# Semaphore clean-up across the gens-exponential squaring phase, the expert-token loads and the zero-count waits

A Trainium2 kernel in raw Bass, reviewed for correctness before it was run.

## The reference

~~~python
import numpy as np
import jax
import jax.numpy as jnp
def _softmax(x, axis=-1):
    return jax.nn.softmax(x, axis=axis)
def _gelu(x):
    return jax.nn.gelu(x, approximate=True)
def _silu(x):
    return jax.nn.silu(x)
def _sigmoid(x):
    return jax.nn.sigmoid(x)
def _layernorm(x, axis=-1, eps=1e-05):
    m = jnp.mean(x, axis=axis, keepdims=True)
    v = jnp.var(x, axis=axis, keepdims=True)
    return (x - m) / jnp.sqrt(v + eps)
def _scatter_add(tgt, idx, src, axis=0):
    return tgt.at[idx].add(src)
def _segment_sum(src, seg, n):
    return jax.ops.segment_sum(src, seg, n)
kernel_name = 'mk_early_fusion_embed_d1_tok_img1024_r4_daff3d'
def setup_inputs(seed: int=0):
    np.random.seed(seed)
    _w = jnp.asarray
    def _rec_inputs():
        import jax
        import jax.numpy as jnp
        _rk = jax.random.key(seed)
        x = -0.000348323 + 0.999952 * jax.random.normal(jax.random.fold_in(_rk, 1), (16, 3, 96, 96), jnp.float32)
        x_txt = jax.random.randint(jax.random.fold_in(_rk, 51), (16, 128), 0, 8000, jnp.int32)
        return (x, x_txt)
    x, x_txt = _rec_inputs()
    def _L0_tok_setup():
        import jax, jax.numpy as jnp
        import numpy as np
        from jax import lax
        PATCH = 16
        key = jax.random.key(seed)
        k1, k2 = jax.random.split(key)
        B, C, IMG, HID = (32, 3, 96, 256)
        inputs = jax.random.normal(k1, (B, C, IMG, IMG), dtype=jnp.float32)
        flat = C * PATCH * PATCH
        W = jax.random.normal(k2, (flat, HID), dtype=jnp.float32) / np.sqrt(flat)
        return {'inputs': inputs, 'W': W}
    _L0_tok_all = _L0_tok_setup()
    _L0_tok_in = {k: v for k, v in _L0_tok_all.items() if k in ('W',)}
    del _L0_tok_all
    def _L0_txt_setup():
        import jax, jax.numpy as jnp
        import numpy as np
        NUM_VOCAB = 8000
        NUM_HIDDEN = 256
        W_INIT_STDEV = 0.02
        key = jax.random.key(seed)
        k_w, k_x = jax.random.split(key)
        w = jax.random.normal(k_w, (NUM_VOCAB, NUM_HIDDEN), dtype=jnp.float32) * W_INIT_STDEV
        x = jax.random.randint(k_x, (8, 512), 0, NUM_VOCAB, dtype=jnp.int64)
        return {'x': x, 'num_ctx': 0, 'w': w}
    _L0_txt_all = _L0_txt_setup()
    _L0_txt_in = {k: v for k, v in _L0_txt_all.items() if k in ('w',)}
    del _L0_txt_all
    def _L0_attn_setup():
        import jax, jax.numpy as jnp
        import numpy as np
        from math import sqrt
        N_HEAD = 16
        W_SCALE = 0.02
        def _reference_tuple_inner(x, W_dq, W_uq, W_dkv, W_uk, W_uv, W_o):
            B, T, C = x.shape
            nh = N_HEAD
            hs = C // nh
            n_kvl = W_dkv.shape[0]
            k_eff = (W_dq.T @ W_uq.T @ W_uk).reshape(nh, hs, n_kvl)
            v_eff = jnp.transpose((W_uv.T @ W_o.T).reshape(n_kvl, nh, hs), (1, 0, 2))
            c_kv = x @ W_dkv.T
            q = x @ W_dq.T @ W_uq.T
            q = q.reshape(B, T, nh, hs)
            q_lat = jnp.einsum('bqhd,hdl->bhql', q, k_eff)
            attn = jnp.einsum('bhql,bkl->bhqk', q_lat, c_kv) / sqrt(hs)
            causal = jnp.tril(jnp.ones((T, T), dtype=bool))
            attn = jnp.where(causal[None, None], attn, -jnp.inf)
            attn = jax.nn.softmax(attn, axis=-1)
            y_lat = jnp.einsum('bhqk,bkl->bhql', attn, c_kv)
            y = jnp.einsum('bhql,hld->bqhd', y_lat, v_eff).reshape(B, T, C)
            return (y, c_kv)
        key = jax.random.key(seed)
        ks = jax.random.split(key, 7)
        B, T, C = (2, 512, 256)
        QL, KVL = (128, 128)
        return {'x': jax.random.normal(ks[0], (B, T, C), dtype=jnp.float32), 'W_dq': jax.random.normal(ks[1], (QL, C), dtype=jnp.float32) * W_SCALE, 'W_uq': jax.random.normal(ks[2], (C, QL), dtype=jnp.float32) * W_SCALE, 'W_dkv': jax.random.normal(ks[3], (KVL, C), dtype=jnp.float32) * W_SCALE, 'W_uk': jax.random.normal(ks[4], (C, KVL), dtype=jnp.float32) * W_SCALE, 'W_uv': jax.random.normal(ks[5], (C, KVL), dtype=jnp.float32) * W_SCALE, 'W_o': jax.random.normal(ks[6], (C, C), dtype=jnp.float32) * W_SCALE}
    _L0_attn_all = _L0_attn_setup()
    _L0_attn_in = {k: v for k, v in _L0_attn_all.items() if k in ('W_dq', 'W_uq', 'W_dkv', 'W_uk', 'W_uv', 'W_o')}
    del _L0_attn_all
    def _L0_ffn_setup():
        import jax, jax.numpy as jnp
        import numpy as np
        from jax.scipy.linalg import expm
        B, S, D, E, K, NROT = (2, 512, 256, 8, 2, 3)
        EPS = 1e-05
        def _gelu(x):
            return jax.nn.gelu(x, approximate=False)
        def _forward(x, ln_gamma, ln_beta, abel_w, abel_b, moe_gate_w, moe_gate_b, ew1, eb1, ew2, eb2, gens, gc_w, gc_b):
            residual = x
            mu = jnp.mean(x, axis=-1, keepdims=True)
            var = jnp.mean((x - mu) ** 2, axis=-1, keepdims=True)
            xn = (x - mu) * jax.lax.rsqrt(var + EPS) * ln_gamma + ln_beta
            abel_out = _gelu(xn @ abel_w + abel_b)
            logits = xn @ moe_gate_w + moe_gate_b
            topw, topi = jax.lax.top_k(logits, K)
            topw = jax.nn.softmax(topw, axis=-1)
            w_dense = jnp.sum(jax.nn.one_hot(topi, E, dtype=xn.dtype) * topw[..., None], axis=-2)
            h = _gelu(jnp.einsum('bsd,edh->ebsh', xn, ew1) + eb1[:, None, None, :])
            eo = jnp.einsum('ebsh,ehd->ebsd', h, ew2) + eb2[:, None, None, :]
            moe_out = jnp.einsum('ebsd,bse->bsd', eo, w_dense)
            for i in range(NROT):
                moe_out = moe_out @ expm(gens[i])
            combined = jnp.concatenate([abel_out, moe_out], axis=-1)
            gate = jax.nn.sigmoid(combined @ gc_w + gc_b)
            mixed = abel_out * (1.0 - gate) + moe_out * gate
            return residual + mixed
        key = jax.random.key(seed)
        ks = jax.random.split(key, 16)
        sc = 0.02
        x = jax.random.normal(ks[0], (B, S, D), jnp.float32)
        ln_gamma = 1.0 + sc * jax.random.normal(ks[1], (D,), jnp.float32)
        ln_beta = sc * jax.random.normal(ks[2], (D,), jnp.float32)
        abel_w = sc * jax.random.normal(ks[3], (D, D), jnp.float32)
        abel_b = sc * jax.random.normal(ks[4], (D,), jnp.float32)
        moe_gate_w = sc * jax.random.normal(ks[5], (D, E), jnp.float32)
        moe_gate_b = sc * jax.random.normal(ks[6], (E,), jnp.float32)
        ew1 = sc * jax.random.normal(ks[7], (E, D, 2 * D), jnp.float32)
        eb1 = sc * jax.random.normal(ks[8], (E, 2 * D), jnp.float32)
        ew2 = sc * jax.random.normal(ks[9], (E, 2 * D, D), jnp.float32)
        eb2 = sc * jax.random.normal(ks[10], (E, D), jnp.float32)
        g = sc * jax.random.normal(ks[11], (NROT, D, D), jnp.float32)
        gens = 0.5 * (g - jnp.swapaxes(g, -1, -2))
        gc_w = sc * jax.random.normal(ks[12], (2 * D, 1), jnp.float32)
        gc_b = sc * jax.random.normal(ks[13], (1,), jnp.float32)
        return dict(x=x, ln_gamma=ln_gamma, ln_beta=ln_beta, abel_w=abel_w, abel_b=abel_b, moe_gate_w=moe_gate_w, moe_gate_b=moe_gate_b, ew1=ew1, eb1=eb1, ew2=ew2, eb2=eb2, gens=gens, gc_w=gc_w, gc_b=gc_b)
    _L0_ffn_all = _L0_ffn_setup()
    _L0_ffn_in = {k: v for k, v in _L0_ffn_all.items() if k in ('ln_gamma', 'ln_beta', 'abel_w', 'abel_b', 'moe_gate_w', 'moe_gate_b', 'ew1', 'eb1', 'ew2', 'eb2', 'gens', 'gc_w', 'gc_b')}
    del _L0_ffn_all
    return {'x': x, 'x_txt': x_txt, 'L0_tok_W': _L0_tok_in['W'], 'L0_txt_w': _L0_txt_in['w'], 'L0_attn_W_dq': _L0_attn_in['W_dq'], 'L0_attn_W_uq': _L0_attn_in['W_uq'], 'L0_attn_W_dkv': _L0_attn_in['W_dkv'], 'L0_attn_W_uk': _L0_attn_in['W_uk'], 'L0_attn_W_uv': _L0_attn_in['W_uv'], 'L0_attn_W_o': _L0_attn_in['W_o'], 'L0_ffn_ln_gamma': _L0_ffn_in['ln_gamma'], 'L0_ffn_ln_beta': _L0_ffn_in['ln_beta'], 'L0_ffn_abel_w': _L0_ffn_in['abel_w'], 'L0_ffn_abel_b': _L0_ffn_in['abel_b'], 'L0_ffn_moe_gate_w': _L0_ffn_in['moe_gate_w'], 'L0_ffn_moe_gate_b': _L0_ffn_in['moe_gate_b'], 'L0_ffn_ew1': _L0_ffn_in['ew1'], 'L0_ffn_eb1': _L0_ffn_in['eb1'], 'L0_ffn_ew2': _L0_ffn_in['ew2'], 'L0_ffn_eb2': _L0_ffn_in['eb2'], 'L0_ffn_gens': _L0_ffn_in['gens'], 'L0_ffn_gc_w': _L0_ffn_in['gc_w'], 'L0_ffn_gc_b': _L0_ffn_in['gc_b']}
def reference(x, x_txt, L0_tok_W, L0_txt_w, L0_attn_W_dq, L0_attn_W_uq, L0_attn_W_dkv, L0_attn_W_uk, L0_attn_W_uv, L0_attn_W_o, L0_ffn_ln_gamma, L0_ffn_ln_beta, L0_ffn_abel_w, L0_ffn_abel_b, L0_ffn_moe_gate_w, L0_ffn_moe_gate_b, L0_ffn_ew1, L0_ffn_eb1, L0_ffn_ew2, L0_ffn_eb2, L0_ffn_gens, L0_ffn_gc_w, L0_ffn_gc_b):
    import jax
    import jax.numpy as jnp
    def _L0_tok_ref(inputs, W):
        import jax, jax.numpy as jnp
        import numpy as np
        from jax import lax
        PATCH = 16
        B, C, H, Wimg = inputs.shape
        patches = lax.conv_general_dilated_patches(inputs, filter_shape=[PATCH, PATCH], window_strides=[PATCH, PATCH], padding='VALID', dimension_numbers=('NCHW', 'HWIO', 'NCHW'))
        patches = patches.reshape(B, -1, C * PATCH * PATCH)
        return jnp.einsum('bnf,fh->bnh', patches, W)
    def _L0_txt_ref(x, num_ctx, w):
        import jax, jax.numpy as jnp
        import numpy as np
        NUM_VOCAB = 8000
        NUM_HIDDEN = 256
        W_INIT_STDEV = 0.02
        num_vocab, num_hidden = w.shape
        if num_ctx > 0:
            x_flat = jnp.reshape(x, (-1, num_hidden))
            logits = jnp.einsum('th,vh->tv', x_flat, w)
            return jnp.reshape(logits, (-1, num_ctx, num_vocab))
        else:
            bs = x.shape[0]
            x_flat = jnp.reshape(x, (-1,))
            emb = jnp.take(w, x_flat, axis=0)
            return jnp.reshape(emb, (bs, -1, num_hidden))
    def _L0_attn_ref(x, W_dq, W_uq, W_dkv, W_uk, W_uv, W_o):
        import jax, jax.numpy as jnp
        import numpy as np
        from math import sqrt
        N_HEAD = 16
        W_SCALE = 0.02
        def _reference_tuple_inner(x, W_dq, W_uq, W_dkv, W_uk, W_uv, W_o):
            B, T, C = x.shape
            nh = N_HEAD
            hs = C // nh
            n_kvl = W_dkv.shape[0]
            k_eff = (W_dq.T @ W_uq.T @ W_uk).reshape(nh, hs, n_kvl)
            v_eff = jnp.transpose((W_uv.T @ W_o.T).reshape(n_kvl, nh, hs), (1, 0, 2))
            c_kv = x @ W_dkv.T
            q = x @ W_dq.T @ W_uq.T
            q = q.reshape(B, T, nh, hs)
            q_lat = jnp.einsum('bqhd,hdl->bhql', q, k_eff)
            attn = jnp.einsum('bhql,bkl->bhqk', q_lat, c_kv) / sqrt(hs)
            causal = jnp.tril(jnp.ones((T, T), dtype=bool))
            attn = jnp.where(causal[None, None], attn, -jnp.inf)
            attn = jax.nn.softmax(attn, axis=-1)
            y_lat = jnp.einsum('bhqk,bkl->bhql', attn, c_kv)
            y = jnp.einsum('bhql,hld->bqhd', y_lat, v_eff).reshape(B, T, C)
            return (y, c_kv)
        return _reference_tuple_inner(x, W_dq, W_uq, W_dkv, W_uk, W_uv, W_o)[0]
    def _L0_ffn_ref(x, ln_gamma, ln_beta, abel_w, abel_b, moe_gate_w, moe_gate_b, ew1, eb1, ew2, eb2, gens, gc_w, gc_b):
        import jax, jax.numpy as jnp
        import numpy as np
        from jax.scipy.linalg import expm
        B, S, D, E, K, NROT = (2, 512, 256, 8, 2, 3)
        EPS = 1e-05
        def _gelu(x):
            return jax.nn.gelu(x, approximate=False)
        def _forward(x, ln_gamma, ln_beta, abel_w, abel_b, moe_gate_w, moe_gate_b, ew1, eb1, ew2, eb2, gens, gc_w, gc_b):
            residual = x
            mu = jnp.mean(x, axis=-1, keepdims=True)
            var = jnp.mean((x - mu) ** 2, axis=-1, keepdims=True)
            xn = (x - mu) * jax.lax.rsqrt(var + EPS) * ln_gamma + ln_beta
            abel_out = _gelu(xn @ abel_w + abel_b)
            logits = xn @ moe_gate_w + moe_gate_b
            topw, topi = jax.lax.top_k(logits, K)
            topw = jax.nn.softmax(topw, axis=-1)
            w_dense = jnp.sum(jax.nn.one_hot(topi, E, dtype=xn.dtype) * topw[..., None], axis=-2)
            h = _gelu(jnp.einsum('bsd,edh->ebsh', xn, ew1) + eb1[:, None, None, :])
            eo = jnp.einsum('ebsh,ehd->ebsd', h, ew2) + eb2[:, None, None, :]
            moe_out = jnp.einsum('ebsd,bse->bsd', eo, w_dense)
            for i in range(NROT):
                moe_out = moe_out @ expm(gens[i])
            combined = jnp.concatenate([abel_out, moe_out], axis=-1)
            gate = jax.nn.sigmoid(combined @ gc_w + gc_b)
            mixed = abel_out * (1.0 - gate) + moe_out * gate
            return residual + mixed
        return _forward(x, ln_gamma, ln_beta, abel_w, abel_b, moe_gate_w, moe_gate_b, ew1, eb1, ew2, eb2, gens, gc_w, gc_b)
    h = _L0_tok_ref(x, L0_tok_W)
    h = jnp.concatenate([h, _L0_txt_ref(x_txt, 0, L0_txt_w)], axis=1)
    h = h + _L0_attn_ref(_layernorm(h, axis=-1), L0_attn_W_dq, L0_attn_W_uq, L0_attn_W_dkv, L0_attn_W_uk, L0_attn_W_uv, L0_attn_W_o)
    h = h + _L0_ffn_ref(_layernorm(h, axis=-1), L0_ffn_ln_gamma, L0_ffn_ln_beta, L0_ffn_abel_w, L0_ffn_abel_b, L0_ffn_moe_gate_w, L0_ffn_moe_gate_b, L0_ffn_ew1, L0_ffn_eb1, L0_ffn_ew2, L0_ffn_eb2, L0_ffn_gens, L0_ffn_gc_w, L0_ffn_gc_b)
    return h
_drawn_inputs = setup_inputs
def setup_inputs(seed=0):
    import zlib
    import numpy as np
    out = dict(_drawn_inputs(seed))
    spreads = {}
    factors = {'L0_attn_W_dq': 8.0,
     'L0_attn_W_uq': 8.0,
     'L0_attn_W_uk': 8.0,
     'L0_ffn_ln_gamma': 8.0,
     'L0_ffn_ln_beta': 8.0,
     'L0_ffn_abel_b': 8.0,
     'L0_ffn_moe_gate_w': 2.844,
     'L0_ffn_moe_gate_b': 8.0,
     'L0_ffn_eb1': 8.0,
     'L0_ffn_eb2': 8.0,
     'L0_ffn_gens': 6.369,
     'L0_ffn_gc_w': 8.0}
    for name, (base, spread) in spreads.items():
        noise = np.random.default_rng([zlib.crc32(name.encode()), seed]).standard_normal(out[name].shape)
        drawn = base * np.exp(spread * noise) if base else spread * noise
        out[name] = jnp.asarray(drawn.astype(out[name].dtype))
    for name, factor in factors.items():
        out[name] = (out[name] * factor).astype(out[name].dtype)
    return out
~~~

## The kernel before

This version passed the check below.

Parts that the change does not touch are left out, as marked.

~~~python
from contextlib import ExitStack
import concourse.bass as bass
from concourse import mybir
F32 = mybir.dt.float32
BF16 = mybir.dt.bfloat16
I32 = mybir.dt.int32
ACT = mybir.ActivationFunctionType
ALU = mybir.AluOpType
AX = mybir.AxisListType.X
RMAX = bass.bass_isa.ReduceOp.max
NB, NPATCH, NTXT = 16, 36, 128
NQ = NPATCH + NTXT
PAIRS = NB // 2
TP = 2 * NQ
PROWS = 2 * NPATCH
ROWS = (128, 128, PROWS)
TILES = 3 * PAIRS
D = 256
FC = 768 // 128
HEADS, HD = 16, 16
VW = HD + 1
VROW = HEADS * VW + 16
E, HID = 8, 512
SLOT_TILES = (2 * NB * NQ + E * 127) // 128
EPS = 1e-5
TERMS = 6
FACT = [1.0]
for _k in range(1, TERMS + 1):
    FACT.append(FACT[-1] * _k)
class Chain:
    def __init__(self, eng, sem):
        self.eng, self.sem, self.base, self.n = eng, sem, 0, 0
    def __call__(self, ins):
        ins.then_inc(self.sem, 1)
        self.n += 1
        self.eng.wait_ge(self.sem, self.base + self.n)
    def loop(self, base):
        self.base, self.n = base, 0
def early_fusion_program(nc, ins, out):
    ctx = ExitStack()
    with ctx:
        def sb(name, shape, dt=F32):
            return ctx.enter_context(nc.sbuf_tensor(name, shape, dt))
        def sem(name):
            return ctx.enter_context(nc.semaphore(name))
# ... lines 46 to 57 left out
        R = sb("R", [128, 2, D])
        AW = 29504
# ... lines 60 to 102 left out
        X = take(3 * 2 * D).rearrange("p (g k n) -> p g k n", g=3, k=2)
        XT = take(3 * 2 * D).rearrange("p (g k n) -> p g k n", g=3, k=2)
        EX = take(3 * 2 * D).rearrange("p (g k n) -> p g k n", g=3, k=2)
        EXT = take(3 * 2 * D).rearrange("p (g k n) -> p g k n", g=3, k=2)
# ... lines 107 to 115 left out
        G = [take(TILES * D).rearrange("p (t d) -> p t d", t=TILES) for _ in range(2)]
# ... lines 117 to 134 left out
        valid = sb("valid", [128, TILES])
        slot0 = sb("slot0", [128, SLOT_TILES])
        tri = sb("tri", [128, 128])
        ones = sb("ones", [128, 128])
        TE = [128, TILES, E]
# ... lines 140 to 144 left out
        slots = [sb(f"slots{k}", [128, TILES], I32) for k in range(2)]
        cmp = sb("cmp", [128, SLOT_TILES, E - 1])
        exf = sb("exf", [128, SLOT_TILES])
        exi = sb("exi", [128, SLOT_TILES], I32)
        rows = sb("rows", [128, 8])
        expo = sb("expo", [128, 4], I32)
        zg = sb("zg", [128, 8])
        ps = ctx.enter_context(nc.psum_tensor("ps", [128, 8, 512], F32))
        xg = nc.dram_tensor("xg", (SLOT_TILES * 128, D), F32, kind="Internal").ap()
        eod = nc.dram_tensor("eod", (SLOT_TILES * 128, D), F32, kind="Internal").ap()
        names = """ld_attn ld_ids ld_gens ld_ffn ld_exp ld_route gath0 gath pads
            prep_mm prep_cp cleared ones_set
            emb_mm emb_cp emb_tr emb_ev ln1_var ln1_rs x_ready x_tr xT_cp lat_mm lat_cp
            q_mm q_cp k_mm k_cp v_mm v_cp
            scores shifted probs p_tr pt_txt pt_patch pv yt
            y_tr y_ev ln2_var ln2_rs x2_ready ln3_var ln3_rs x3_ready xn_ready xn_tr xnT_cp ag_mm ag_ev
            h_res xn_kept
            dve_step act_step pool_step
            norm_part norm_all scale_ready x_scaled hr_mm hr_ev e_tr eT_cp sq_mm sq_ev sqT_mm sqT_cp fin_ready
            rmul rmul_ev
            rt_m rt_mm rt_ev slots_ready gap_ready gates sent
            tok_ld0 tok_ld1 tok_tr tokT_cp up_mm up_ev gelu hid_tr hidT_cp down_mm eo_ready eo_st0 eo_st1
            abel_done back0 back1 back2 mix m_tr mT_cp mr_mm mr_ev z_ready z_exp res_ready out_st0 out_st1 zdone""".split()
        S = {n: sem(n) for n in names}
        s = type("Sems", (), S)
        block = ctx.enter_context(nc.Block())
        def tile3(t3, expr, u):
            return t3[0:ROWS[u], bass.ds(3 * expr + u, 1), :].rearrange("p a d -> p (a d)")
        def pair_loop(eng, body):
            body(0, 0, True, False)
            with eng.Fori(0, (PAIRS - 2) // 2) as i:
                for u in range(2):
                    body(2 * i + (1 + u), (1 + u) % 2, False, False)
            body(PAIRS - 1, (PAIRS - 1) % 2, False, True)
        @block.sync
        def _(sp):
            sp.dma_start(ids[:], ins["ids"]).then_inc(s.ld_ids, 16)
            sp.dma_start(ident[:], ins["ident"]).then_inc(s.ld_attn, 16)
            sp.dma_start(patches, ins["patches"].rearrange("(c p) n -> p c n", p=128)).then_inc(s.ld_attn, 16)
            sp.dma_start(wtok, ins["wtok"].rearrange("(c p) n -> p c n", p=128)).then_inc(s.ld_attn, 16)
            for dst, name in ((p_uq, "uq"), (p_uk, "uk"), (p_uv, "uv"), (p_o, "o_t"), (wdq, "dq_t"),
                              (wdkv, "dkv_t"), (wag, "ag")):
                sp.dma_start(dst, ins[name].rearrange("(c p) n -> p c n", p=128)).then_inc(s.ld_attn, 16)
            for dst, name in ((p_dq, "dq_pad"), (wuq, "uq_pad"), (identb[:], "identb"), (maskb[:], "maskb")):
                sp.dma_start(dst, ins[name]).then_inc(s.ld_attn, 16)
            for dst, name in ((gam, "gamma"), (bet, "beta"), (agb, "ag_b"), (gcw, "gc_w"), (gcb, "gc_b")):
                sp.dma_start(dst[:], ins[name].partition_broadcast(128)).then_inc(s.ld_ffn, 16)
            for dst, name in ((valid, "valid"), (tri, "tri"), (em8, "em8"), (slot0, "slot0")):
                sp.dma_start(dst[:], ins[name]).then_inc(s.ld_route, 16)
            sp.wait_ge(s.cleared, 1)
            zero = xn_all[:, :, :]
            for c in range(SLOT_TILES // TILES):
                sp.dma_start(xg[c * TILES * 128:(c + 1) * TILES * 128, :].rearrange("(t p) d -> p t d", p=128),
                             zero).then_inc(s.pads, 16)
            sp.wait_ge(s.ag_ev, PAIRS)
            sp.wait_ge(s.xn_kept, PAIRS)
            sp.dma_start(X, ins["gens"].rearrange("g (k p) n -> p g k n", p=128)).then_inc(s.ld_gens, 16)
            sp.dma_start(XT, ins["gens_t"].rearrange("g (k p) n -> p g k n", p=128)).then_inc(s.ld_gens, 16)
            for e in range(E):
                sp.dma_start(w1[:, e, :].rearrange("p (k n) -> p k n", k=2),
                             ins["ew1"][e].rearrange("(k p) n -> p k n", p=128)).then_inc(s.ld_exp, 16)
                sp.dma_start(w2[:, e, :].rearrange("p (k n) -> p k n", k=4),
                             ins["ew2"][e].rearrange("(k p) n -> p k n", p=128)).then_inc(s.ld_exp, 16)
            sp.dma_start(eb1.rearrange("p e n -> p (e n)"),
                         ins["eb1"].rearrange("e n -> (e n)").partition_broadcast(128)).then_inc(s.ld_exp, 16)
            sp.dma_start(eb2.rearrange("p e n -> p (e n)"),
                         ins["eb2"].rearrange("e n -> (e n)").partition_broadcast(128)).then_inc(s.ld_exp, 16)
            sp.wait_ge(s.sent, 16 * 2 * TILES)
            sp.wait_ge(s.fin_ready, 2)
            with sp.Fori(0, SLOT_TILES // 2) as i:
                for p, ld in ((0, s.tok_ld0), (1, s.tok_ld1)):
                    t = 2 * i + p
                    sp.wait_ge(s.tok_tr, t - 1 if p else t)
                    sp.dma_start(tok[p], xg[bass.ds(t * 128, 128), :]).then_inc(ld, 16)
            with sp.Fori(0, PAIRS // 2) as i:
                for p, st in ((0, s.out_st0), (1, s.out_st1)):
                    j = 2 * i + p
                    sp.wait_ge(s.res_ready, j + 1)
                    for u in range(2):
                        b = 2 * j + u
                        sp.dma_start(out[bass.ds(b, 1), NPATCH:NQ, :].rearrange("b n d -> (b n) d"),
                                     res[p][:, u, :]).then_inc(st, 16)
                        sp.dma_start(out[bass.ds(b, 1), 0:NPATCH, :].rearrange("b n d -> (b n) d"),
                                     res[p][NPATCH * u:NPATCH * (u + 1), 2, :]).then_inc(st, 16)
            sp.wait_ge(s.out_st0, 64 * PAIRS // 2)
            sp.wait_ge(s.out_st1, 64 * PAIRS // 2)
        @block.gpsimd
        def _(pool):
# ... lines 233 to 235 left out
            for b in range(NB):
                pool.indirect_dma_start(
                    out=h_all[:, 3 * (b // 2) + b % 2, :], out_offset=None, in_=ins["txt_w"],
                    in_offset=bass.IndirectOffsetOnAxis(ap=ids[:, b:b + 1], axis=0),
                ).then_inc(s.gath0 if b < 2 else s.gath, 16)
            pool.memset(pre_all[:], 0.0)
            pool.memset(mv[:], 1.0)
# ... lines 243 to 249 left out
            pool.wait_ge(s.ld_ffn, 80)
            pool.wait_ge(s.pads, 16 * (SLOT_TILES // TILES))
            def finish_rows(c):
                pool.wait_ge(s.x2_ready, c + 1)
# ... lines 254 to 267 left out
            with pool.Fori(0, PAIRS) as c:
                step.loop(c)
                finish_rows(c)
            pool.wait_ge(s.norm_part, 1)
            pool.partition_all_reduce(rows[:, 7:8], rows[:, 6:7], 128, RMAX).then_inc(s.norm_all, 1)
            pool.wait_ge(s.slots_ready, 1)
            for t in range(TILES):
                n = ROWS[t % 3]
                for k in range(2):
                    pool.indirect_dma_start(
                        out=xg, out_offset=bass.IndirectOffsetOnAxis(ap=slots[k][0:n, t:t + 1], axis=0),
                        in_=xn_all[0:n, t, :], in_offset=None).then_inc(s.sent, 16)
            pool.wait_ge(s.eo_st0, 16 * SLOT_TILES // 2)
            pool.wait_ge(s.eo_st1, 16 * SLOT_TILES // 2)
            pool.wait_ge(s.down_mm, SLOT_TILES)
            for t in range(TILES):
                n = ROWS[t % 3]
# ... lines 285 to 290 left out
        def _(pe):
# ... lines 292 to 333 left out
                    last = pe.matmul(ps[:, 4 + g, 0:TP], ket[:, g * 128:(g + 1) * 128], lat[:, 1, :],
                                     start=True, stop=True)
                    if g % 2:
                        last.then_inc(s.k_mm, 1)
                pe.wait_ge(s.k_cp, 2 * a + 1)
                for b in range(2):
                    at = b * NQ
                    pe.matmul(ps[:, 4, b * D:(b + 1) * D], lat[:, 1, at + NPATCH:at + NQ], ve, start=True, stop=True)
                    last = pe.matmul(ps[0:NPATCH, 5, b * D:(b + 1) * D], lat[:, 1, at:at + NPATCH], ve,
                                     start=True, stop=True)
                last.then_inc(s.v_mm, 1)
            def score(n, p, b, half):
                pe.wait_ge(s.shifted, n)
                for i in range(4):
                    pe.matmul(ps[:, i, 0:2 * NQ + 2 * NPATCH], identb[:], maskb[:], start=True, stop=False,
                              skip_group_check=True)
                at = b * NQ
                for gg in range(2):
                    g = 2 * half + gg
                    for i in range(4):
                        r = slice(32 * i, 32 * i + 32)
                        pe.matmul(ps[:, i, gg * NQ:(gg + 1) * NQ], qT[p][r, g, at + NPATCH:at + NQ],
                                  kT[p][r, g, at:at + NQ], start=False, stop=True, skip_group_check=True)
                for gg in range(2):
                    g = 2 * half + gg
# ... lines 359 to 387 left out
                    for g in range(4):
                        last = pe.transpose(ps[0:ROWS[u], 4 + u, g * 128:(g + 1) * 128],
                                            yTs[p][:, g, at:at + ROWS[u]], ident[:])
                last.then_inc(s.y_tr, 1)
            def turn_xn(c):
                pe.wait_ge(s.xn_ready, c + 1)
                for k in range(2):
                    for u, at in ((2, 0), (0, PROWS), (1, PROWS + 128)):
                        n = ROWS[u]
                        last = pe.transpose(ps[:, 6 + k, at:at + n], xnw[0:n, u, k * 128:(k + 1) * 128],
                                            ident[0:n, 0:n])
                last.then_inc(s.xn_tr, 1)
            def abel_and_gate(c, first_free):
                pe.wait_ge(s.xnT_cp, c + 1)
                for u, at, bank in ((0, PROWS, 6), (1, PROWS + 128, 7), (2, 0, 5)):
                    n = ROWS[u]
                    last = acc(ps[0:n, bank, 0:D + E], [(xnT[:, k, at:at + n], wag[:, k, :]) for k in range(2)])
                last.then_inc(s.ag_mm, 1)
            def round_(j, k, par, first, last):
                n = 4 * j + k
                a = j + 1
                c = j - 1
                no_prev = first and k == 0
                q = 2 * n - 2
                prev_par = par if k else 1 - par
                pb, ph = ((k - 1) % 4) // 2, (k - 1) % 2
                rp = (k + 1) % 2
                if not no_prev:
                    pe.wait_ge(s.probs, n)
                    if not (first and k == 1):
                        pe.wait_ge(s.pt_txt, q)
                        pe.wait_ge(s.pt_patch, q)
# ... lines 420 to 422 left out
                    pe.wait_ge(s.pt_patch, q + 1)
                if k == 0 and not last:
                    embed(a)
                if k == 1 and not first:
                    turn_y(c, 1 - par)
                if k == 2 and not last:
                    turn_x(a)
                if k == 3:
                    if not last:
                        latents(a)
                    if not first:
                        turn_xn(c)
                    if not last:
                        if not first:
                            pe.wait_ge(s.xnT_cp, c + 1)
                        queries_keys_values(a)
                        pe.wait_ge(s.k_cp, 2 * a + 2)
                        pe.wait_ge(s.v_cp, a + 1)
                    if not first:
                        abel_and_gate(c, None)
                if not no_prev:
                    if k == 0 and not last:
                        pe.wait_ge(s.emb_ev, a + 1)
                    if k == 1 and not first:
                        pe.wait_ge(s.y_ev, c + 1)
                    if k == 2 and not last:
                        pe.wait_ge(s.xT_cp, a + 1)
                    if k == 3 and not first:
                        pe.wait_ge(s.ag_ev, c + 1)
                    turn_probs(q + 1, 1, rp)
                score(n, par, k // 2, k % 2)
                if not no_prev:
# ... lines 455 to 465 left out
            pair_loop(pe, pair)
            n = 4 * PAIRS
            q = 2 * n - 2
            lp = (PAIRS - 1) % 2
            pe.wait_ge(s.probs, n)
            pe.wait_ge(s.yt, q)
            for gp in range(2):
                pe.wait_ge(s.pt_txt, q + gp)
                pe.wait_ge(s.pt_patch, q + gp)
                turn_probs(q + gp, gp, 1)
                weigh_values(q + gp, gp, lp, 1, 2 + gp)
            pe.wait_ge(s.yt, q + 2)
            turn_y(PAIRS - 1, lp)
            turn_xn(PAIRS - 1)
            pe.wait_ge(s.y_ev, PAIRS)
            abel_and_gate(PAIRS - 1, None)
            pe.wait_ge(s.ag_ev, PAIRS)
            def product(bank, lhsT, rhs):
                for m in range(2):
                    last = acc(ps[:, bank, m * D:(m + 1) * D],
                               [(lhsT[:, k, m * 128:(m + 1) * 128], rhs[:, k, :]) for k in range(2)])
                return last
            def turn(bank, src):
                for a in range(2):
                    for b in range(2):
                        last = pe.transpose(ps[:, bank, a * D + b * 128:a * D + (b + 1) * 128],
                                            src[:, b, a * 128:(a + 1) * 128], ident[:])
                return last
            pe.wait_ge(s.rt_m, 1)
            ms = msum[:, :, :].rearrange("p t e -> p (t e)")
            pe.matmul(ps[:, 6, 0:TILES * E], tri[:], ms, start=True, stop=True)
            pe.matmul(ps[:, 7, 0:TILES * E], ones[:], ms, start=True, stop=True).then_inc(s.rt_mm, 1)
            pe.wait_ge(s.x_scaled, 1)
            for d in range(TERMS - 1):
                for g in range(3):
                    if d:
                        pe.wait_ge(s.hr_ev, 3 * (d - 1) + g + 1)
                    product(g, XT[:, g], EX[:, g]).then_inc(s.hr_mm, 1)
            for g in range(3):
                pe.wait_ge(s.hr_ev, 3 * (TERMS - 2) + g + 1)
                turn(3 + g, EX[:, g]).then_inc(s.e_tr, 1)
            pe.wait_ge(s.eT_cp, 3)
            squarings = pe.value_load(expo[0:1, 1:2], min_val=1, max_val=126)
            with pe.Fori(0, squarings) as i:
                for g in range(3):
                    pe.wait_ge(s.sqT_cp, 3 * i)
                    product(g, EXT[:, g], EX[:, g]).then_inc(s.sq_mm, 1)
                for g in range(3):
                    pe.wait_ge(s.sq_ev, 3 * i + g + 1)
                    turn(3 + g, EX[:, g]).then_inc(s.sqT_mm, 1)
            pe.wait_ge(s.fin_ready, 1)
            product(0, EXT[:, 1], EX[:, 2]).then_inc(s.rmul, 1)
            pe.wait_ge(s.rmul_ev, 1)
            product(1, EXT[:, 0], EX[:, 1]).then_inc(s.rmul, 1)
            pe.wait_ge(s.ld_exp, 16 * (2 * E + 2))
            pe.wait_ge(s.fin_ready, 2)
            def in_tile(ldcount, t, p):
                pe.wait_ge((s.tok_ld0, s.tok_ld1)[p], ldcount)
                pe.wait_ge(s.tokT_cp, t)
                for c in range(2):
                    last = pe.transpose(ps[:, 0, c * 128:(c + 1) * 128], tok[p][:, c * 128:(c + 1) * 128], ident[:])
                last.then_inc(s.tok_tr, 1)
            def up(t, p):
                e = pe.value_load(exi[0:1, bass.ds(t, 1)], min_val=0, max_val=E - 1)
                pe.wait_ge(s.tokT_cp, t + 1)
                if not (isinstance(t, int) and t < 2):
                    pe.wait_ge(s.up_ev, t - 1)
                for k in range(2):
                    w = w1[:, bass.ds(e, 1), k * HID:(k + 1) * HID].rearrange("p a n -> p (a n)")
                    last = pe.matmul(ps[:, 1 + p, :], tokT[p][:, k, :], w, start=(k == 0), stop=(k == 1))
                last.then_inc(s.up_mm, 1)
                return e
            def turn_hid(t, p):
                pe.wait_ge(s.gelu, t + 1)
                pe.wait_ge(s.hidT_cp, t)
                for c in range(4):
                    last = pe.transpose(ps[:, 3, c * 128:(c + 1) * 128], hid[p][:, c * 128:(c + 1) * 128], ident[:])
                last.then_inc(s.hid_tr, 1)
            def down(t, p, peeled):
                e = pe.value_load(exi[0:1, bass.ds(t, 1)], min_val=0, max_val=E - 1)
                pe.wait_ge(s.hidT_cp, t + 1)
                if not peeled:
                    pe.wait_ge(s.eo_ready, t - 1)
                for k in range(4):
                    w = w2[:, bass.ds(e, 1), k * D:(k + 1) * D].rearrange("p a n -> p (a n)")
                    last = pe.matmul(ps[:, 4 + p, 0:D], hidT[p][:, k, :], w, start=(k == 0), stop=(k == 3))
                last.then_inc(s.down_mm, 1)
# ... lines 553 to 562 left out
            down(1, 1, True)
            with pe.Fori(0, SLOT_TILES // 2 - 2) as i:
                for p in range(2):
                    t = 2 * i + (2 + p)
# ... lines 567 to 569 left out
                    down(t, p, False)
            t = SLOT_TILES - 2
            up(t + 1, 1)
            turn_hid(t, 0)
# ... lines 574 to 599 left out
        def _(act):
            step = Chain(act, s.act_step)
            act.preload_act_table_set("natural_log_exp_and_others")
            def copy(o, i_):
                return act.activation(o, i_, ACT.Copy)
            def norm_scale(var_ready, rs_ready, a, ch):
# ... lines 606 to 608 left out
            def embed(a):
                act.wait_ge(s.emb_mm, a + 1)
                copy(embT, ps[:, 4, 0:2 * PROWS].rearrange("p (c n) -> p c n", c=2)).then_inc(s.emb_cp, 1)
            def x_out(a):
                act.wait_ge(s.x_tr, a + 1)
# ... lines 614 to 618 left out
            def lat_out(a):
                act.wait_ge(s.lat_mm, a + 1)
                copy(lat, ps[:, 4:6, 0:TP]).then_inc(s.lat_cp, 1)
            def q_out(a, p):
                for half in range(2):
                    act.wait_ge(s.q_mm, 2 * a + half + 1)
                    copy(qT[p][:, 2 * half:2 * half + 2, :], ps[:, 4 + 2 * half:6 + 2 * half, 0:TP]).then_inc(s.q_cp, 1)
            def v_out(a, p):
                act.wait_ge(s.v_mm, a + 1)
# ... lines 628 to 631 left out
            def probs(n, rp):
                act.wait_ge(s.shifted, n + 1)
                act.activation(Pt[rp], Pt[rp], ACT.Exp, scale=0.25)
                act.activation(Pp[rp], Pp[rp], ACT.Exp, scale=0.25).then_inc(s.probs, 1)
            def pt_out(q, gp):
                act.wait_ge(s.p_tr, q + 1)
                copy(PTt[gp], ps[:, 4, :].rearrange("p (i n) -> p i n", i=4)).then_inc(s.pt_txt, 1)
            def y_out(q, gp, p, b, g):
                act.wait_ge(s.pv, q + 1)
# ... lines 641 to 650 left out
            def round_(j, k, par, first, last):
# ... lines 652 to 657 left out
                if k == 0 and not last:
                    embed(a)
                    norm_scale(s.ln1_var, s.ln1_rs, a, step)
                if k == 1 and not first:
                    norm_scale(s.ln2_var, s.ln2_rs, c, step)
                if k == 2:
# ... lines 664 to 667 left out
                if k == 3:
                    if not last:
                        lat_out(a)
                    if not first:
                        act.wait_ge(s.xn_tr, c + 1)
                        copy(xnT, ps[:, 6:8, 0:TP]).then_inc(s.xnT_cp, 1)
                    if not last:
                        q_out(a, 1 - par)
# ... lines 676 to 682 left out
            def pair(j, par, first, last):
                if first:
                    step.loop(1)
                elif last:
                    step.loop(3 * (PAIRS - 1) - 1)
                else:
                    step.loop(3 * j - 1)
                for k in range(4):
                    round_(j, k, par, first, last)
                assert step.n == (1 if first else 2 if last else 3)
            pair_loop(act, pair)
            n = 4 * PAIRS
            q = 2 * n - 2
            for gp in range(2):
                pt_out(q + gp, gp)
                y_out(q + gp, gp, (PAIRS - 1) % 2, 1, 2 + gp)
            c = PAIRS - 1
            norm_scale(s.ln2_var, s.ln2_rs, c, step)
            norm_scale(s.ln3_var, s.ln3_rs, c, step)
            act.wait_ge(s.xn_tr, c + 1)
            copy(xnT, ps[:, 6:8, 0:TP]).then_inc(s.xnT_cp, 1)
            act.wait_ge(s.gap_ready, 1)
            act.activation(wt2[:], m2[:], ACT.Exp).then_inc(s.gates, 1)
            for g in range(3):
                act.wait_ge(s.e_tr, g + 1)
                copy(EXT[:, g], ps[:, 3 + g, :].rearrange("p (k n) -> p k n", k=2)).then_inc(s.eT_cp, 1)
            squarings = act.value_load(expo[0:1, 1:2], min_val=1, max_val=126) if hasattr(act, "value_load") else None
            with act.Fori(0, squarings) as i:
                for g in range(3):
                    act.wait_ge(s.sqT_mm, 3 * i + g + 1)
                    copy(EXT[:, g], ps[:, 3 + g, :].rearrange("p (k n) -> p k n", k=2)).then_inc(s.sqT_cp, 1)
            act.wait_ge(s.ag_ev, PAIRS)
            act.activation(pre_all[:, :, 0:D], pre_all[:, :, 0:D], ACT.Gelu).then_inc(s.abel_done, 1)
            def tokT_out(t, p, peeled):
                act.wait_ge(s.tok_tr, t + 1)
                if not peeled:
                    act.wait_ge(s.up_mm, t - 1)
                copy(tokT[p], ps[:, 0, 0:D].rearrange("p (c n) -> p c n", c=2)).then_inc(s.tokT_cp, 1)
            def gelu(t, p, peeled):
                act.wait_ge(s.up_ev, t + 1)
                if not peeled:
                    act.wait_ge(s.hid_tr, t - 1)
                act.activation(hid[p], pre[p], ACT.Gelu).then_inc(s.gelu, 1)
            def hidT_out(t, p, peeled):
                act.wait_ge(s.hid_tr, t + 1)
                if not peeled:
                    act.wait_ge(s.down_mm, t - 1)
                copy(hidT[p], ps[:, 3, :].rearrange("p (c n) -> p c n", c=4)).then_inc(s.hidT_cp, 1)
            def store(t, p):
                act.wait_ge(s.eo_ready, t + 1)
# ... lines 733 to 743 left out
            store(1, 1)
            with act.Fori(0, SLOT_TILES // 2 - 2) as i:
                for p in range(2):
                    t = 2 * i + (2 + p)
# ... lines 748 to 750 left out
                    store(t, p)
            t = SLOT_TILES - 2
            gelu(t + 1, 1, False)
            hidT_out(t, 0, False)
# ... lines 755 to 757 left out
            def rotated(j, p):
                act.wait_ge(s.m_tr, j + 1)
                copy(moeT[p], ps[:, 0:2, 0:TP]).then_inc(s.mT_cp, 1)
                act.wait_ge(s.z_ready, j + 1)
                act.activation(zg[:, 3 * p:3 * p + 3], zg[:, 3 * p:3 * p + 3], ACT.Exp, scale=-1.0).then_inc(s.z_exp, 1)
# ... lines 763 to 766 left out
        def _(dve):
# ... lines 768 to 775 left out
            def spread(src, var_ready):
# ... lines 777 to 783 left out
                step(last)
                dve.tensor_scalar(veps[:], mv[:, :, 1], EPS, None, ALU.add).then_inc(var_ready, 1)
            def refine(rs_ready, a):
                dve.wait_ge(rs_ready, a + 1)
# ... lines 788 to 807 left out
            def shift(n, rp):
# ... lines 809 to 814 left out
                dve.tensor_tensor(Pp[rp], sp_, mxp[:].unsqueeze(3).to_broadcast([NPATCH, 4, 2, NPATCH]),
                                  ALU.subtract).then_inc(s.shifted, 1)
            def pt_out(q, gp):
                dve.wait_ge(s.p_tr, q + 1)
# ... lines 819 to 875 left out
            A_STEPS, C_STEPS = 5, 8 + 5 + 5
            PER = A_STEPS + C_STEPS + 4
# ... lines 878 to 896 left out
            dve.wait_ge(s.ld_route, 64)
            dve.wait_ge(s.ag_ev, PAIRS)
            logits = pre_all[:, :, D:D + E]
            def bt(x):
# ... lines 901 to 943 left out
            CE = [128, SLOT_TILES, E - 1]
# ... lines 945 to 948 left out
            dve.wait_ge(s.gates, 1)
            step(dve.tensor_scalar(m1[:], wt2[:], 1.0, None, ALU.add))
            step(dve.reciprocal(wt1[:], m1[:]))
            step(dve.tensor_tensor(wt2[:], wt2[:], wt1[:], ALU.mult))
            dve.wait_ge(s.ld_gens, 32)
            step(dve.tensor_reduce(rows[:, 0:6].rearrange("p (g k) -> p g k", g=3), X, AX, ALU.add,
                                   apply_absolute_value=True))
            dve.tensor_reduce(rows[:, 6:7], rows[:, 0:6], AX, ALU.max).then_inc(s.norm_part, 1)
            dve.wait_ge(s.norm_all, 1)
            step(dve.tensor_scalar(expo[:, 0:1], rows[:, 7:8].bitcast(I32), 23, None, ALU.logical_shift_right))
            step(dve.tensor_scalar(expo[:, 1:2], expo[:, 0:1], -124, 1, ALU.add, ALU.max))
            step(dve.tensor_scalar(expo[:, 2:3], expo[:, 1:2], -1, 127, ALU.mult, ALU.add))
            step(dve.tensor_scalar(rows[:, 6:7].bitcast(I32), expo[:, 2:3], 23, None, ALU.logical_shift_left))
            fl = lambda t: t.rearrange("p g k n -> p (g k n)")
            dve.tensor_scalar(fl(X), fl(X), rows[:, 6:7], None, ALU.mult)
            dve.memset(ident2, 0.0)
            step(dve.tensor_scalar(fl(XT), fl(XT), rows[:, 6:7], None, ALU.mult))
            for k in range(2):
                last = dve.tensor_copy(ident2[:, k, k * 128:(k + 1) * 128], ident[:])
            step(last)
            step(dve.tensor_scalar(fl(EX), fl(X), 1.0 / FACT[TERMS], None, ALU.mult))
            for g in range(3):
                last = dve.scalar_tensor_tensor(out=EX[:, g], in0=ident2, scalar=1.0 / FACT[TERMS - 1], in1=EX[:, g],
                                                op0=ALU.mult, op1=ALU.add)
            last.then_inc(s.x_scaled, 1)
            for d in range(TERMS - 1):
                for g in range(3):
                    dve.wait_ge(s.hr_mm, 3 * d + g + 1)
                    src_ = ps[:, g, :].rearrange("p (k n) -> p k n", k=2)
                    if d < TERMS - 2:
                        ins_ = dve.scalar_tensor_tensor(out=EX[:, g], in0=ident2, scalar=1.0 / FACT[TERMS - 2 - d],
                                                        in1=src_, op0=ALU.mult, op1=ALU.add)
                    else:
                        ins_ = dve.tensor_copy(EX[:, g], src_)
                    ins_.then_inc(s.hr_ev, 1)
            squarings = dve.value_load(expo[0:1, 1:2], min_val=1, max_val=126)
            dve.wait_ge(s.hr_ev, 3 * (TERMS - 1))
            with dve.Fori(0, squarings) as i:
                for g in range(3):
                    dve.wait_ge(s.sq_mm, 3 * i + g + 1)
                    dve.wait_ge(s.sqT_mm, 3 * i)
                    dve.scalar_tensor_tensor(out=EX[:, g], in0=EX[:, g], scalar=2.0,
                                             in1=ps[:, g, :].rearrange("p (k n) -> p k n", k=2),
                                             op0=ALU.mult, op1=ALU.add).then_inc(s.sq_ev, 1)
                dve.wait_ge(s.sq_ev, 3 * i + 3)
            dve.wait_ge(s.sqT_cp, 3 * squarings)
            for g in range(3):
                dve.tensor_tensor(EX[:, g], EX[:, g], ident2, ALU.add)
                last = dve.tensor_tensor(EXT[:, g], EXT[:, g], ident2, ALU.add)
            last.then_inc(s.fin_ready, 1)
            dve.wait_ge(s.rmul, 1)
            dve.tensor_copy(EX[:, 1], ps[:, 0, :].rearrange("p (k n) -> p k n", k=2)).then_inc(s.rmul_ev, 1)
            dve.wait_ge(s.rmul, 2)
            dve.tensor_copy(R[:], ps[:, 1, :].rearrange("p (k n) -> p k n", k=2)).then_inc(s.fin_ready, 1)
            dve.wait_ge(s.abel_done, 1)
            dve.wait_ge(s.fin_ready, 2)
            for t in range(TILES):
                step(dve.tensor_tensor_reduce(ysum[:], pre_all[:, t, 0:D], gcw[:, 0:D], 1.0, 0.0, ALU.mult, ALU.add,
                                              zab[:, t:t + 1]))
            def up_out(t, p, peeled):
                e = dve.value_load(exi[0:1, bass.ds(t, 1)], min_val=0, max_val=E - 1)
                dve.wait_ge(s.up_mm, t + 1)
                if not peeled:
# ... lines 1012 to 1014 left out
            def down_out(t, p, stored):
                e = dve.value_load(exi[0:1, bass.ds(t, 1)], min_val=0, max_val=E - 1)
                dve.wait_ge(s.down_mm, t + 1)
                if stored is not None:
                    dve.wait_ge((s.eo_st0, s.eo_st1)[p], stored)
                dve.tensor_tensor(eo[p], ps[:, 4 + p, 0:D], eb2[:, bass.ds(e, 1), :].rearrange("p a n -> p (a n)"),
# ... lines 1021 to 1023 left out
            up_out(1, 1, True)
            down_out(0, 0, None)
            up_out(2, 0, False)
            down_out(1, 1, None)
            with dve.Fori(0, SLOT_TILES // 2 - 2) as i:
                for p in range(2):
                    t = 2 * i + (2 + p)
                    up_out(t + 1, 1 - p, False)
                    down_out(t, p, 16 * i + 16)
            t = SLOT_TILES - 2
            up_out(t + 1, 1, False)
            down_out(t, 0, 16 * (t // 2))
            down_out(t + 1, 1, 16 * (t // 2))
            mixbase = step.n + step.base if isinstance(step.base, int) else None
            sel = lambda x, j, u: x[0:ROWS[u], bass.ds(3 * j + u, 1)]
            def mix(j, p, b0):
# ... lines 1040 to 1061 left out
                step(dve.tensor_tensor(z3, zmo[:, 0:3], zab[:, bass.ds(3 * j, 3)], ALU.add))
                dve.tensor_scalar(z3, z3, gcb[:, 0:1], None, ALU.add).then_inc(s.z_ready, 1)
                for u in range(3):
                    n = ROWS[u]
# ... lines 1066 to 1078 left out
            MIX_STEPS = 8
# ... lines 1080 to 1090 left out
def kernel(**inputs):
# ... lines 1092 to 1110 left out
    arrays = {
# ... lines 1112 to 1125 left out
        "em8": np.tile(np.arange(E, dtype=np.float32) - 8, (128, 1)),
        "slot0": np.tile(128 * np.arange(SLOT_TILES, dtype=np.float32), (128, 1)),
    }
    nc = bacc.Bacc("TRN2", target_bir_lowering=False, num_devices=1)
    ins = {k: nc.dram_tensor("in_" + k, a.shape, mybir.dt.from_np(a.dtype), kind="ExternalInput").ap()
           for k, a in arrays.items()}
    out = nc.dram_tensor("out", (NB, NQ, D), F32, kind="ExternalOutput").ap()
# ... lines 1133 to 1136 left out
~~~

## The change

The change removes redundant synchronisation without altering any arithmetic. The first transposes of `EX` now count on `sqT_mm`/`sqT_cp`, so `e_tr` and `eT_cp` disappear and every count on `sqT_mm` and `sqT_cp` in the squaring loop moves up by three. The first two token-tile loads are peeled out of the sync engine's loop, and each later load waits only for the tile that last used its buffer. Waits for a static count of zero are dropped through a helper, an unused argument is removed, and the semaphores live in a `SimpleNamespace`.

~~~diff
--- before.py
+++ after.py
@@ -1,5 +1,6 @@
 from contextlib import ExitStack
+from types import SimpleNamespace
 import concourse.bass as bass
 from concourse import mybir
 F32 = mybir.dt.float32
 BF16 = mybir.dt.bfloat16
@@ -159,16 +160,18 @@
             scores shifted probs p_tr pt_txt pt_patch pv yt
             y_tr y_ev ln2_var ln2_rs x2_ready ln3_var ln3_rs x3_ready xn_ready xn_tr xnT_cp ag_mm ag_ev
             h_res xn_kept
             dve_step act_step pool_step
-            norm_part norm_all scale_ready x_scaled hr_mm hr_ev e_tr eT_cp sq_mm sq_ev sqT_mm sqT_cp fin_ready
+            norm_part norm_all scale_ready x_scaled hr_mm hr_ev sq_mm sq_ev sqT_mm sqT_cp fin_ready
             rmul rmul_ev
             rt_m rt_mm rt_ev slots_ready gap_ready gates sent
             tok_ld0 tok_ld1 tok_tr tokT_cp up_mm up_ev gelu hid_tr hidT_cp down_mm eo_ready eo_st0 eo_st1
             abel_done back0 back1 back2 mix m_tr mT_cp mr_mm mr_ev z_ready z_exp res_ready out_st0 out_st1 zdone""".split()
-        S = {n: sem(n) for n in names}
-        s = type("Sems", (), S)
+        s = SimpleNamespace(**{n: sem(n) for n in names})
         block = ctx.enter_context(nc.Block())
+        def after(eng, sem_, count):
+            if not (isinstance(count, int) and count <= 0):
+                eng.wait_ge(sem_, count)
         def tile3(t3, expr, u):
             return t3[0:ROWS[u], bass.ds(3 * expr + u, 1), :].rearrange("p a d -> p (a d)")
         def pair_loop(eng, body):
             body(0, 0, True, False)
@@ -210,12 +213,14 @@
             sp.dma_start(eb2.rearrange("p e n -> p (e n)"),
                          ins["eb2"].rearrange("e n -> (e n)").partition_broadcast(128)).then_inc(s.ld_exp, 16)
             sp.wait_ge(s.sent, 16 * 2 * TILES)
             sp.wait_ge(s.fin_ready, 2)
-            with sp.Fori(0, SLOT_TILES // 2) as i:
+            sp.dma_start(tok[0], xg[0:128, :]).then_inc(s.tok_ld0, 16)
+            sp.dma_start(tok[1], xg[128:256, :]).then_inc(s.tok_ld1, 16)
+            with sp.Fori(0, SLOT_TILES // 2 - 1) as i:
                 for p, ld in ((0, s.tok_ld0), (1, s.tok_ld1)):
-                    t = 2 * i + p
-                    sp.wait_ge(s.tok_tr, t - 1 if p else t)
+                    t = 2 * i + (2 + p)
+                    sp.wait_ge(s.tok_tr, t - 1)
                     sp.dma_start(tok[p], xg[bass.ds(t * 128, 128), :]).then_inc(ld, 16)
             with sp.Fori(0, PAIRS // 2) as i:
                 for p, st in ((0, s.out_st0), (1, s.out_st1)):
                     j = 2 * i + p
@@ -342,9 +347,9 @@
                     last = pe.matmul(ps[0:NPATCH, 5, b * D:(b + 1) * D], lat[:, 1, at:at + NPATCH], ve,
                                      start=True, stop=True)
                 last.then_inc(s.v_mm, 1)
             def score(n, p, b, half):
-                pe.wait_ge(s.shifted, n)
+                after(pe, s.shifted, n)
                 for i in range(4):
                     pe.matmul(ps[:, i, 0:2 * NQ + 2 * NPATCH], identb[:], maskb[:], start=True, stop=False,
                               skip_group_check=True)
                 at = b * NQ
@@ -396,9 +401,9 @@
                         n = ROWS[u]
                         last = pe.transpose(ps[:, 6 + k, at:at + n], xnw[0:n, u, k * 128:(k + 1) * 128],
                                             ident[0:n, 0:n])
                 last.then_inc(s.xn_tr, 1)
-            def abel_and_gate(c, first_free):
+            def abel_and_gate(c):
                 pe.wait_ge(s.xnT_cp, c + 1)
                 for u, at, bank in ((0, PROWS, 6), (1, PROWS + 128, 7), (2, 0, 5)):
                     n = ROWS[u]
                     last = acc(ps[0:n, bank, 0:D + E], [(xnT[:, k, at:at + n], wag[:, k, :]) for k in range(2)])
@@ -438,9 +443,9 @@
                         queries_keys_values(a)
                         pe.wait_ge(s.k_cp, 2 * a + 2)
                         pe.wait_ge(s.v_cp, a + 1)
                     if not first:
-                        abel_and_gate(c, None)
+                        abel_and_gate(c)
                 if not no_prev:
                     if k == 0 and not last:
                         pe.wait_ge(s.emb_ev, a + 1)
                     if k == 1 and not first:
@@ -477,9 +482,9 @@
             pe.wait_ge(s.yt, q + 2)
             turn_y(PAIRS - 1, lp)
             turn_xn(PAIRS - 1)
             pe.wait_ge(s.y_ev, PAIRS)
-            abel_and_gate(PAIRS - 1, None)
+            abel_and_gate(PAIRS - 1)
             pe.wait_ge(s.ag_ev, PAIRS)
             def product(bank, lhsT, rhs):
                 for m in range(2):
                     last = acc(ps[:, bank, m * D:(m + 1) * D],
@@ -502,14 +507,13 @@
                         pe.wait_ge(s.hr_ev, 3 * (d - 1) + g + 1)
                     product(g, XT[:, g], EX[:, g]).then_inc(s.hr_mm, 1)
             for g in range(3):
                 pe.wait_ge(s.hr_ev, 3 * (TERMS - 2) + g + 1)
-                turn(3 + g, EX[:, g]).then_inc(s.e_tr, 1)
-            pe.wait_ge(s.eT_cp, 3)
+                turn(3 + g, EX[:, g]).then_inc(s.sqT_mm, 1)
             squarings = pe.value_load(expo[0:1, 1:2], min_val=1, max_val=126)
             with pe.Fori(0, squarings) as i:
                 for g in range(3):
-                    pe.wait_ge(s.sqT_cp, 3 * i)
+                    pe.wait_ge(s.sqT_cp, 3 * i + 3)
                     product(g, EXT[:, g], EX[:, g]).then_inc(s.sq_mm, 1)
                 for g in range(3):
                     pe.wait_ge(s.sq_ev, 3 * i + g + 1)
                     turn(3 + g, EX[:, g]).then_inc(s.sqT_mm, 1)
@@ -520,9 +524,9 @@
             pe.wait_ge(s.ld_exp, 16 * (2 * E + 2))
             pe.wait_ge(s.fin_ready, 2)
             def in_tile(ldcount, t, p):
                 pe.wait_ge((s.tok_ld0, s.tok_ld1)[p], ldcount)
-                pe.wait_ge(s.tokT_cp, t)
+                after(pe, s.tokT_cp, t)
                 for c in range(2):
                     last = pe.transpose(ps[:, 0, c * 128:(c + 1) * 128], tok[p][:, c * 128:(c + 1) * 128], ident[:])
                 last.then_inc(s.tok_tr, 1)
             def up(t, p):
@@ -536,9 +540,9 @@
                 last.then_inc(s.up_mm, 1)
                 return e
             def turn_hid(t, p):
                 pe.wait_ge(s.gelu, t + 1)
-                pe.wait_ge(s.hidT_cp, t)
+                after(pe, s.hidT_cp, t)
                 for c in range(4):
                     last = pe.transpose(ps[:, 3, c * 128:(c + 1) * 128], hid[p][:, c * 128:(c + 1) * 128], ident[:])
                 last.then_inc(s.hid_tr, 1)
             def down(t, p, peeled):
@@ -703,14 +707,14 @@
             copy(xnT, ps[:, 6:8, 0:TP]).then_inc(s.xnT_cp, 1)
             act.wait_ge(s.gap_ready, 1)
             act.activation(wt2[:], m2[:], ACT.Exp).then_inc(s.gates, 1)
             for g in range(3):
-                act.wait_ge(s.e_tr, g + 1)
-                copy(EXT[:, g], ps[:, 3 + g, :].rearrange("p (k n) -> p k n", k=2)).then_inc(s.eT_cp, 1)
-            squarings = act.value_load(expo[0:1, 1:2], min_val=1, max_val=126) if hasattr(act, "value_load") else None
+                act.wait_ge(s.sqT_mm, g + 1)
+                copy(EXT[:, g], ps[:, 3 + g, :].rearrange("p (k n) -> p k n", k=2)).then_inc(s.sqT_cp, 1)
+            squarings = act.value_load(expo[0:1, 1:2], min_val=1, max_val=126)
             with act.Fori(0, squarings) as i:
                 for g in range(3):
-                    act.wait_ge(s.sqT_mm, 3 * i + g + 1)
+                    act.wait_ge(s.sqT_mm, 3 * i + (g + 4))
                     copy(EXT[:, g], ps[:, 3 + g, :].rearrange("p (k n) -> p k n", k=2)).then_inc(s.sqT_cp, 1)
             act.wait_ge(s.ag_ev, PAIRS)
             act.activation(pre_all[:, :, 0:D], pre_all[:, :, 0:D], ACT.Gelu).then_inc(s.abel_done, 1)
             def tokT_out(t, p, peeled):
@@ -985,14 +989,14 @@
             dve.wait_ge(s.hr_ev, 3 * (TERMS - 1))
             with dve.Fori(0, squarings) as i:
                 for g in range(3):
                     dve.wait_ge(s.sq_mm, 3 * i + g + 1)
-                    dve.wait_ge(s.sqT_mm, 3 * i)
+                    dve.wait_ge(s.sqT_mm, 3 * i + 3)
                     dve.scalar_tensor_tensor(out=EX[:, g], in0=EX[:, g], scalar=2.0,
                                              in1=ps[:, g, :].rearrange("p (k n) -> p k n", k=2),
                                              op0=ALU.mult, op1=ALU.add).then_inc(s.sq_ev, 1)
                 dve.wait_ge(s.sq_ev, 3 * i + 3)
-            dve.wait_ge(s.sqT_cp, 3 * squarings)
+            dve.wait_ge(s.sqT_cp, 3 * squarings + 3)
             for g in range(3):
                 dve.tensor_tensor(EX[:, g], EX[:, g], ident2, ALU.add)
                 last = dve.tensor_tensor(EXT[:, g], EXT[:, g], ident2, ALU.add)
             last.then_inc(s.fin_ready, 1)
~~~

## The check

The check is the build for the chip, then a run in the instruction-level simulator with its race detector on. The run must end, and the outputs must be finite and agree with the reference within bounds. The ways it can end:

A. it passes
B. a data race: two accesses to the same memory (SBUF, PSUM or DRAM) that nothing orders, a PSUM bank conflict among them
C. a semaphore race: a wait that different increments can meet, or an increment or clear that is not ordered with a wait and can change what the wait sees
D. deadlock or hang: instructions wait on each other for ever, whether the build finds the cycle, the simulator stops, or the run times out
E. NaN or inf turns up in an output or on the way
F. wrong values: finite, but they differ from the reference by more than the check allows
G. a read of memory that was never written or still holds another tile's data, or an access out of bounds
H. the build refuses the kernel: no space, an operand or instruction that the hardware rules do not allow, or a check of the builder such as low-precision accumulation
I. the chip stops the program with an error

## The review, before the run

The riskiest part is merging `e_tr`/`eT_cp` into `sqT_mm`/`sqT_cp`, because three engines must agree on an offset of three.

**Increments.** PE adds three to `sqT_mm` before the loop and three per trip. ACT does the same on `sqT_cp`. Each semaphore has one incrementing engine, in program order, so no other increment can meet a wait.

**PE, trip i.** It needs `EXT` from the initial copies (i=0) or from trip i-1. That is 3 + 3i copies, and the line is `pe.wait_ge(s.sqT_cp, 3 * i + 3)`. The removed `pe.wait_ge(s.eT_cp, 3)` is the i=0 case. The same wait shows that ACT has finished reading banks 3 to 5 before `turn(3 + g, ...)` rewrites them.

**ACT, trip i.** `3 * i + (g + 4)` is three initial turns, 3i loop turns and turn g. Trip 0 waits for 4, 5 and 6. The overwrite of `EXT[:, g]` follows PE's product that read it, because that product precedes the turn on PE.

**DVE, trip i.** Writing `EX[:, g]` must follow both its product and the previous turns. `sq_mm >= 3i+g+1` gives the first. `sqT_mm >= 3i+3` gives the second: the initial turns at i=0, trip i-1 afterwards.

**Exit.** The total on `sqT_cp` is 3 + 3·squarings, and the wait is `3 * squarings + 3`. Leaving out the 3 would have let DVE add `ident2` to `EXT` before the last copies. With squarings=1 the counts are sqT_mm 6 and sqT_cp 6, and every wait is reachable. There is no cycle: the initial turns depend only on `hr_ev`, and the first product only on the initial copies.

**Product banks.** Banks 0 to 2 are free for the first squaring because PE has waited for `hr_ev` up to 15. In later trips the `sq_ev` waits cover them.

**`expo` reads.** ACT's `value_load` follows `sqT_mm`, which follows `x_scaled`, which follows DVE's write of `expo`. Dropping the `hasattr` fallback changes nothing if `value_load` exists; a `None` trip count could hardly have passed before.

**Token loads.** SLOT_TILES = 6264 // 128 = 48, so the peeled loads take t=0,1 and 23 trips take t=2..47. The last slice ends at row 6144, the size of `xg`.

Tile t overwrites `tok[p]`, last read by tile t-2, whose transposes bring `tok_tr` to t-1. The wait is `sp.wait_ge(s.tok_tr, t - 1)`: t=2 waits for 1 and t=3 for 2. The old even wait was one tile stricter than needed.

A load on `tok_ld0` is issued only after PE has waited for the previous one and transposed it. Only one DMA per semaphore is therefore in flight, which is what the Trainium skill's DMA page (DMA: Bandwidth & Descriptors) asks for. `tok_ld1` behaves alike. The peeled loads still follow `sent` and `fin_ready >= 2`, and the totals per parity stay at 24 loads.

**Zero waits.** `after` skips only Python integers at or below zero: `shifted` at n=0, and `tokT_cp` and `hidT_cp` at t=0. Such waits ordered nothing. Counts built from loop registers are not `int` and are still emitted.

**Names.** Every visible use of `e_tr` and `eT_cp` is converted, and both visible calls of `abel_and_gate` lose the argument. `SimpleNamespace` resolves the same attributes. A leftover use in unshown code would fail at build, but the diff leaves that code untouched.

**Numerics, shapes, initialisation.** No operand, dtype or formula changes, and no buffer loses its first write.

The place that deserves the least trust is the squaring loop's three-way offset, and its counts close on PE, ACT and DVE.

Chances: A 95%, B 1%, C 1%, D 1%, E 0.3%, F 0.5%, G 0.2%, H 0.8%, I 0.2%.

Forecast: A

## The result

The version passed the check.

## Why

The change alters synchronisation and bookkeeping only. The pass agrees with a count of the new values, and the arithmetic was in the version that passed before.

**The merged semaphores.** PE now adds three to `sqT_mm` before the squaring loop and three per trip. ACT adds to `sqT_cp` in the same pattern. For trip i, counted from 0, the waits are these:

- PE waits with `pe.wait_ge(s.sqT_cp, 3 * i + 3)`. That covers the three initial copies plus 3i loop copies, so every `EXT[:, g]` the product reads is in place. At i = 0 it does the work of the removed `pe.wait_ge(s.eT_cp, 3)`. Had it stayed at `3 * i`, the first product could have read `EXT` before ACT wrote it.
- ACT waits with `act.wait_ge(s.sqT_mm, 3 * i + (g + 4))`. That is three initial turns, 3i loop turns, then turn g of this trip. In trip 0 the old `3 * i + g + 1` would already have been met by the initial turns, so ACT could have overwritten `EXT` under PE's product with the previous transposes.
- DVE leaves with `dve.wait_ge(s.sqT_cp, 3 * squarings + 3)`, exactly the total. With `3 * squarings`, the adds of `ident2` to `EXT` could have run beside the last three copies.
- DVE's in-loop `dve.wait_ge(s.sqT_mm, 3 * i + 3)` is the least critical of the four. Each product already waits, through `sqT_cp`, for the copies of the earlier turns, so the `sq_mm` wait before it carries the same order.

Each of the two semaphores is incremented by one engine, in program order. A given count therefore always names the same instruction.

The changed waits form no cycle. The initial turns wait on `hr_ev`, the initial copies on those turns, and the first product on those copies.

**The token loads.** `SLOT_TILES` is 6264 // 128 = 48. Two peeled loads and 23 trips of two cover t = 0 to 47. The last slice ends at row 6144, which is the size of `xg`. Leaving the trip count at `SLOT_TILES // 2` would have issued t = 48 and 49, beyond `xg`.

Tile t reuses the buffer of tile t - 2. PE's transposes of that tile bring `tok_tr` to t - 1, which is the wait `sp.wait_ge(s.tok_tr, t - 1)`. One less would have let a DMA write a buffer that PE still reads. The old even-parity wait, `t`, also required the other buffer's tile.

Each load on a given `tok_ld` semaphore is issued after PE has waited for the previous load on it, so two loads never share a semaphore in flight.

**The skipped waits.** `after` drops only Python integers at or below zero, which order nothing. Counts built from a loop register still reach `eng.wait_ge`.

**What the evidence does not settle.** No version with one of these offsets wrong is shown, so each slip above is reasoned from the code and not run. `squarings` depends on the data, and its value in the run is not shown; other values are not run, though the counts close for any value of at least 1. Any gain in speed is also not shown.

## On a chip

A run on a chip is not shown. The reuse of `EX`, `EXT` and PSUM banks 3 to 5 relies on PE finishing the matmuls of each product and turn in program order, since the last one carries the increment; that order is what the Trainium skill's TensorE page (TensorE: Matmul & The Clock Gate) reports as measured on trn2. How the engines and the token DMAs fall in time there, and whether the relaxed even-tile wait saves anything, stays open.

## The review in hindsight

The forecast was right. The deciding step was to write out the merged counts on PE, ACT and DVE, including the exit: "The total on `sqT_cp` is 3 + 3·squarings, and the wait is `3 * squarings + 3`." That closes the riskiest place where the change could have opened a race or a hang. The token loads were settled in the same way, by matching the first loop tiles, t = 2 and t = 3, with the counts 1 and 2.

One step, right as it stands, could have gone further. The review says `sq_mm` gives DVE the order after the product and `sqT_mm` gives the order after the previous turns. That product waits on `sqT_cp` for the copies of those turns, so the `sq_mm` wait gives both. This does not affect the forecast, but it leaves the DVE offset looking as critical as those on PE and ACT.

## What to carry to other kernels

When two semaphores are merged into one, the increments made before the loop shift every later count. Recount each wait on every engine, inside the loop and at the exit, and check that the exit wait equals the full total. When iterations are peeled off a double-buffered load loop, check the trip count, the last index, and that the wait for tile t names the last reader of tile t - 2. Where a wait stands for one load out of a stream, check too that no later load on the same semaphore can be in flight, as the DMA page advises.
